# A change to a kernel

A Trainium2 kernel in raw Bass. Each change is traced through the code before it is run; then its result is given, and at the end why.

## The inputs

From the reference program:

~~~python
kernel_name = 'mk_adj_resnorm_d4_adj_r2_62e921'
~~~

The reference program's inputs, by name, type and shape:

~~~text
x: float32 [64, 128, 128]
adj: float32 [64, 128, 128]
L0_gnn_Wq: float32 [128, 128]
L0_gnn_Wk: float32 [128, 128]
L0_gnn_Wv: float32 [128, 128]
L1_gnn_W_l: float32 [128, 128]
L1_gnn_W_r: float32 [128, 128]
L1_gnn_w_attn: float32 [16]
L2_gnn_W1: float32 [256, 128]
L2_gnn_b1: float32 [128]
L2_gnn_W2: float32 [128, 128]
L2_gnn_b2: float32 [128]
L2_gnn_gamma: float32 [128]
L2_gnn_beta: float32 [128]
L3_gnn_weight: float32 [128, 128]
L3_gnn_bias: float32 [128]
~~~

## The kernel

This version passes the check below. Parts that the changes do not touch are left out, as marked.

~~~python
from contextlib import ExitStack
import concourse.bass as bass
from concourse import mybir
F32 = mybir.dt.float32
ALU = mybir.AluOpType
ACT = mybir.ActivationFunctionType
AX = mybir.AxisListType
P = 128
B = 64
HEADS = 8
HF = P // HEADS
SLOPE = 0.2
# ... lines 13 to 16 left out
RT = P // HEADS
NRT = P // RT
RS = 4
TILES = 10
ECAP = TILES * P
CHUNK = 512
CHUNKS = -(-ECAP // CHUNK)
Q = 4
MARK = 2.0 ** 100
LOWEST = -1e35
# ... lines 27 to 31 left out
class Steps:
    def __init__(self, eng, sem, base=0):
        self.eng, self.sem, self.base, self.n = eng, sem, base, 0
    def add(self, instruction):
        instruction.then_inc(self.sem, 1)
        self.n += 1
    def wait(self):
        self.eng.wait_ge(self.sem, self.base + self.n)
def layer0(nc, e):
    c = ExitStack()
    with c:
# ... lines 43 to 56 left out
        top = sb("top", [P, 2, G])
        ex = sb("ex", [P, 2, G, P])
        den = sb("den", [P, 2, G])
        rden = sb("rden", [P, G])
        pr = sb("pr", [P, 2, G, P])
        prT = sb("prT", [P, 2, G, P])
        res = sb("res", [P, G, P])
# ... lines 64 to 84 left out
        with nc.Block() as block:
# ... lines 86 to 135 left out
            def _(act):
                def front(n, b):
# ... lines 138 to 148 left out
                    for g in range(G):
                        act.activation(ex[:, b, g, :], sm[:, b, g, :], ACT.Exp, bias=top[:, b, g:g + 1],
# ... lines 151 to 164 left out
            def _(v):
                def front(n, b):
                    v.wait_ge(x_in[b], 16 * (n - b) + 32)
                    q = Steps(v, seq_f, 6 * n)
# ... lines 169 to 172 left out
                    q.add(v.tensor_scalar(drop[:, :, :], ain[:, b, :, :], 0.0, NEG, ALU.is_equal, ALU.mult))
# ... lines 174 to 179 left out
                    v.tensor_reduce(top[:, b, :], sm[:, b, :, :], AX.X, ALU.max, negate=True).then_inc(top_ok, 1)
# ... lines 181 to 186 left out
                def back(n, b):
                    q = Steps(v, seq_b, 3 * n)
# ... lines 189 to 191 left out
                    q.add(v.reciprocal(rden[:, :], den[:, b, :]))
                    q.wait()
                    for g in range(G):
                        m = v.scalar_tensor_tensor(pr[:, b, g, :], ex[:, b, g, :], rden[:, g:g + 1], ain[:, b, g, :],
                                                   ALU.mult, ALU.add)
                    m.then_inc(pr_ok, 1)
                    v.wait_ge(o_mm, n + 1)
                    v.tensor_tensor(res[:, :, :], grp(bO), xin[:, b, :, :], ALU.add).then_inc(res_ok, 1)
                    v.wait_ge(res_ok, n + 1)
                    q.add(v.tensor_reduce(mean[:, :], res[:, :, :], AX.X, ALU.add))
                    q.wait()
                    q.add(v.tensor_scalar(mean[:, :], mean[:, :], 1.0 / P, None, ALU.mult))
                    q.wait()
                    v.tensor_tensor(cur[:, bass.ds(n * G, G), :], res[:, :, :],
                                    mean[:, :].unsqueeze(2).broadcast_to([P, G, P]), ALU.subtract).then_inc(cen_ok, 1)
                    v.wait_ge(cen_ok, n + 1)
                pipeline(v, front, back)
def prepare(nc, e):
    c = ExitStack()
    with c:
# ... lines 212 to 218 left out
        with nc.Block() as block:
# ... lines 220 to 232 left out
            def _(v):
                q = Steps(v, seq)
                v.wait_ge(sum_mm, 1)
                q.add(v.tensor_copy(e.first[:, :], bank[:, 0:B]))
                q.add(v.tensor_scalar(e.unfirst[:, :], bank[:, 0:B], -1.0, None, ALU.mult))
# ... lines 238 to 241 left out
                q.add(v.tensor_scalar(worst[:, 0:1], worst[:, 0:1], float(ECAP), None, ALU.is_gt))
# ... lines 243 to 248 left out
def packed_buffers(nc, c, tag, slots, row_slots):
# ... lines 250 to 258 left out
    s.after = sb("after", [P, ECAP], BF16)
    s.SI = sb("SI", [P, 4, ECAP], F32R)
    s.SIb = sb("SIb", [P, ECAP], BF16)
    s.SJ = sb("SJ", [P, slots, ECAP], F32R)
# ... lines 263 to 269 left out
    s.res = sb("res", [P, Q, P])
# ... lines 271 to 290 left out
def chunk(k):
    return slice(CHUNK * k, min(CHUNK * (k + 1), ECAP))
# ... lines 293 to 296 left out
def every_step(eng, step, extra):
    step(0, -1, False)
    for pos in range(8):
        step(0, pos, False)
    with eng.Fori(1, B // 8 - 1) as K:
        for pos in range(8):
            step(K, pos, True)
    for n in range(B - 8, B + extra):
        step(n // 8, n % 8, False)
# ... lines 306 to 318 left out
def number_rows(v, e, s, K, pos, late):
    n, b = 8 * K + pos, pos % 2
    q = Steps(v, s.seq_p, n)
# ... lines 322 to 324 left out
    q.add(v.tensor_tensor_scan(s.number[:, :], e.ones[:, :], s.ain[:, b, :], e.first[:, bass.ds(n, 1)], ALU.mult, ALU.add))
# ... lines 326 to 328 left out
    v.tensor_tensor(s.C[:, b, :], s.number[:, :], s.ain[:, b, :], ALU.mult).then_inc(s.c_ok, 1)
# ... lines 330 to 364 left out
        m = pe.matmul(bank[:, P * (j - 4 * k):P * (j - 4 * k) + P], s.SIb[:, P * j:P * j + P], e.identb[:, :],
                      start=True, stop=True)
    m.then_inc(s.s_mm, 1)
def evacuate_rows(act, s, bank, K, pos, k):
    n = 8 * K + pos
    act.wait_ge(s.s_mm, 3 * n + k + 1)
    act.copy(s.SIT[:, pos % s.row_slots, tiles(k).start:tiles(k).stop, :],
             bank[:, 0:width(k)].rearrange("p (j i) -> p j i", i=P)).then_inc(s.sit_ok, 1)
def gather_pairs(pe, s, bank, pos, k):
    w, cs, r = width(k), chunk(k), pos % 4
    pe.matmul(bank[:, 0:w], s.hi[:, 0:P], s.SJ[:, pos % s.slots, cs], start=True, stop=False)
    pe.matmul(bank[:, 0:w], s.lo[:, 0:P], s.SJ[:, pos % s.slots, cs], start=False, stop=False)
    pe.matmul(bank[:, 0:w], s.hi[:, P:2 * P], s.SI[:, r, cs], start=False, stop=False)
    pe.matmul(bank[:, 0:w], s.lo[:, P:2 * P], s.SI[:, r, cs], start=False, stop=True).then_inc(s.u_mm, 1)
def residual(v, e, s, z, i):
    part = e.cur[:, bass.ds(Q * i, Q), :]
    z.add(v.tensor_tensor(part, part, e.rstd[:, bass.ds(Q * i, Q)].unsqueeze(2).broadcast_to([P, Q, P]), ALU.mult))
    z.wait()
    z.add(v.tensor_tensor(s.res[:, :, :], s.res[:, :, :], part, ALU.add))
    z.wait()
def centre(v, e, s, z, i):
    z.add(v.tensor_reduce(s.mean[:, :], s.res[:, :, :], AX.X, ALU.add))
    z.wait()
    z.add(v.tensor_scalar(s.mean[:, :], s.mean[:, :], 1.0 / P, None, ALU.mult))
    z.wait()
    v.tensor_tensor(e.cur[:, bass.ds(Q * i, Q), :], s.res[:, :, :], s.mean[:, :].unsqueeze(2).broadcast_to([P, Q, P]),
                    ALU.subtract).then_inc(s.cen_ok, 1)
def squares(act, e, s, i):
    act.wait_ge(s.cen_ok, i + 1)
    for q in range(Q):
        act.wait_ge(s.sq_ok, Q * i + q + 1)
        act.activation(s.junk[:, :], e.cur[:, Q * i + q, :], ACT.Square,
                       accum_out=e.sqsum[:, bass.ds(Q * i + q, 1)]).then_inc(s.sq_ok, 1)
def layer1_packed(nc, e):
    c = ExitStack()
    with c:
        def sb(name, shape, dt=F32):
            return c.enter_context(nc.sbuf_tensor("b_" + name, shape, dt))
        def sem(name):
            return c.enter_context(nc.semaphore("b_" + name))
        LAG = 6
        W = P + HEADS
        H = Q * HEADS
        s = packed_buffers(nc, c, "b_", 8, 8)
        grs = sb("grs", [P, 8, P])
        t = sb("t", [P, 2, CHUNK])
        vv = sb("vv", [P, 2, CHUNK])
        es = sb("es", [2 * H, ECAP])
        mark = sb("mark", [H, ECAP + 1])
        top = sb("top", [H, ECAP])
        aT = sb("aT", [P, 2, TILES, H])
        wt = sb("wt", [P, 2, TILES, W])
        os = sb("os", [P, 2, Q, W])
        rden = sb("rden", [P, Q, HEADS])
        t_ok = sem("t_ok")
        v_ok = sem("v_ok")
        e_mm = sem("e_mm")
        es_ok = sem("es_ok")
        pad_ok = sem("pad_ok")
        seq_z = sem("seq_z")
        z_ok = sem("z_ok")
        ex_ok = sem("ex_ok")
        at_mm = sem("at_mm")
        at_ok = sem("at_ok")
        g_mm = sem("g_mm")
        w_ok = sem("w_ok")
        wa_ok = sem("wa_ok")
        o_mm = sem("o_mm")
        os_ok = sem("os_ok")
        seq_c = sem("seq_c")
        ring = e.banks[0:3]
        bU = e.banks[3:5]
        bE = e.wide
        def scored(n, inner):
            return inner or 0 <= n < B
        def summed(n, inner):
            return inner or LAG <= n < B + LAG
        def maximised(n, pos, inner):
            return pos % Q == 0 and (inner or Q <= n <= B)
        def softened(n, pos, inner):
# ... lines 445 to 450 stand in the diff
            return 8 // Q * K + (pos - LAG) // Q + 1
        def parity(pos):
            return ((pos - LAG) // Q) % 2
        def pair_bank(pos, k):
            return bU[(pos + k) % 2]
        with nc.Block() as block:
            @block.sync
            def _(sp):
                load_adjacency(sp, e, s)
            @block.gpsimd
            def _(pool):
                pool.memset(s.junk[:, :], 0.0).then_inc(s.sq_ok, 1)
                pool.memset(mark[:, 0:1], 0.0).then_inc(pad_ok, 1)
                pool.memset(mark[:, ECAP:ECAP + 1], 0.0).then_inc(pad_ok, 1)
            @block.tensor
            def _(pe):
                def step(K, pos, inner):
                    n = 8 * K + pos
                    g = n + 1
                    m, ms = n - LAG, (pos - LAG) % 8
                    A, N, S = scored(n, inner), scored(n + 1, inner), summed(n, inner)
                    def gather(k):
                        if inner or 3 * n + k >= 2:
                            pe.wait_ge(v_ok, 3 * n + k - 1)
                        gather_pairs(pe, s, pair_bank(pos, k), pos, k)
                    def score(k):
                        pe.wait_ge(v_ok, 3 * n + k + 1)
                        out = bE[0:2 * H, chunk(k)]
                        pe.matmul(out, e.put_w[:, pos % Q, :], vv[:, (pos + k) % 2, 0:width(k)], start=(pos % Q == 0), stop=False)
                        pe.matmul(out, e.put_m[:, pos % Q, :], s.SI[:, pos % 4, chunk(k)], start=False,
                                  stop=(pos % Q == Q - 1)).then_inc(e_mm, 1)
                    if A:
                        pe.wait_ge(s.lo_ok, n + 1)
                        pe.wait_ge(s.sj_ok, 3 * n + 3)
                        gather(0)
                        if pos % Q == 2 and (inner or n > Q):
                            pe.wait_ge(at_ok, batches(K, pos))
                        gather(1)
                    if inner or 0 <= n < B:
                        pe.wait_ge(s.sit_ok, 3 * n + 3)
                    if S:
                        if inner or m > 0:
                            pe.wait_ge(w_ok, 3 * m)
                            pe.wait_ge(os_ok, m)
                        for k in range(CHUNKS):
                            for j in tiles(k):
                                d = pe.matmul(ring[k][:, P * (j - 4 * k):P * (j - 4 * k) + P],
                                              s.SJ[:, ms, P * j:P * j + P].bitcast(F32), grs[:, ms, :], start=True, stop=True)
                            d.then_inc(g_mm, 1)
                    if A:
                        if pos % Q == 0 and (inner or n > 0):
                            pe.wait_ge(es_ok, batches(K, pos))
                        score(0)
                    if N:
                        pe.wait_ge(s.x_ok, g + 1)
                        if A:
                            pe.wait_ge(v_ok, 3 * n + 2)
                        pe.transpose(pair_bank(pos, 1)[:, 0:P], s.xin[:, (pos + 1) % 2, :], e.ident[:, :]).then_inc(s.xT_mm, 1)
                    if A:
                        gather(2)
                    if N:
                        pe.wait_ge(s.c_ok, g + 1)
                        pe.wait_ge(s.si_ok, g + 1)
                        for k in range(CHUNKS):
                            if S:
                                pe.wait_ge(w_ok, 3 * m + k + 1)
                            number_columns(pe, s, ring[k], pos + 1, k)
                    if A:
                        score(1)
                    if N:
                        pe.wait_ge(s.xT_ok, g + 1)
                        pe.matmul(pair_bank(pos, 1)[:, 0:2 * P], s.xT[:, :], e.WlrT[:, :, :], start=True, stop=True).then_inc(s.p_mm, 1)
                    if A:
                        score(2)
                    if S:
                        pe.wait_ge(w_ok, 3 * m + 3)
                        pe.wait_ge(wa_ok, m + 1)
                        if N:
                            pe.wait_ge(s.sj_ok, 3 * g + 1)
                        for j in range(TILES):
                            d = pe.matmul(ring[0][:, 0:W], s.SIT[:, ms, j, :], wt[:, (pos - LAG) % 2, j, :],
                                          start=(j == 0), stop=(j == TILES - 1))
                        d.then_inc(o_mm, 1)
                    if N:
                        pe.wait_ge(s.sib_ok, g + 1)
                        pe.wait_ge(s.sj_ok, 3 * g + 2)
                        transpose_rows(pe, e, s, ring[1], 0)
                        pe.wait_ge(s.sj_ok, 3 * g + 3)
                        transpose_rows(pe, e, s, ring[2], 1)
                        if S:
                            pe.wait_ge(os_ok, m + 1)
                        transpose_rows(pe, e, s, ring[0], 2)
                    if softened(n, pos, inner):
                        pe.wait_ge(ex_ok, batches(K, pos))
                        if A:
                            pe.wait_ge(v_ok, 3 * n + 3)
                        for j in range(TILES):
# ... lines 548 to 554 stand in the diff
                start_rows(act, e, s, 0, 0, False)
                def step(K, pos, inner):
                    n = 8 * K + pos
                    g = n + 1
                    m = n - LAG
                    i = batches(K, pos)
                    A, N, N2, S = scored(n, inner), scored(n + 1, inner), scored(n + 2, inner), summed(n, inner)
                    def slope(k):
                        act.wait_ge(s.u_mm, 3 * n + k + 1)
# ... lines 564 to 577 stand in the diff
                        if inner or m >= 2:
                            act.wait_ge(o_mm, m - 1)
                        act.copy(wt[:, (pos - LAG) % 2, :, P:W],
                                 aT[:, parity(pos), :, HEADS * q:HEADS * (q + 1)]).then_inc(wa_ok, 1)
                    if N:
                        shorten_rows(act, s, K, pos + 1, inner or g >= 1)
                        act.wait_ge(s.xT_mm, g + 1)
# ... lines 585 to 590 stand in the diff
                        act.wait_ge(s.p_mm, g + 1)
                        if inner or g >= 1:
                            act.wait_ge(s.u_mm, 3 * g)
                        act.copy(s.hi[:, :], pair_bank(pos, 1)[:, 0:2 * P]).then_inc(s.hi_ok, 1)
                        if inner or g >= 8:
                            act.wait_ge(g_mm, 3 * g - 21)
                        act.copy(grs[:, (pos + 1) % 8, :], pair_bank(pos, 1)[:, P:2 * P]).then_inc(s.hi_ok, 1)
                    if N2:
                        normalise_x(act, e, s, K, pos + 2, inner or n >= 0)
                    if softened(n, pos, inner):
                        act.wait_ge(z_ok, i)
                        act.activation(top[:, :], top[:, :], ACT.Exp).then_inc(ex_ok, 1)
                    if S:
                        act.wait_ge(o_mm, m + 1)
                        if (pos - LAG) % Q == 0 and (inner or m >= 2 * Q):
                            act.wait_ge(s.cen_ok, i - 2)
                        act.copy(os[:, parity(pos), (pos - LAG) % Q, :], ring[0][:, 0:W]).then_inc(os_ok, 1)
                    if N:
                        if inner or g >= 8:
                            act.wait_ge(o_mm, g - 7)
                        for k in range(CHUNKS):
                            evacuate_rows(act, s, ring[(k + 1) % 3], K, pos + 1, k)
                    if softened(n, pos, inner):
# ... lines 614 to 622 stand in the diff
                select_rows(v, e, s, 0, 0, False)
                def step(K, pos, inner):
                    n = 8 * K + pos
                    g = n + 1
                    m, q, b = n - LAG, (pos - LAG) % Q, (pos - LAG) % 2
                    i = batches(K, pos)
                    A, N, N2, S = scored(n, inner), scored(n + 1, inner), scored(n + 2, inner), summed(n, inner)
                    def bend(k):
                        v.wait_ge(t_ok, 3 * n + k + 1)
                        if inner or 3 * n + k >= 2:
# ... lines 633 to 638 stand in the diff
                        bend(0)
                        bend(1)
                    if S:
                        v.wait_ge(at_ok, softmaxes(K, pos))
                        if inner or m >= 2:
                            v.wait_ge(o_mm, m - 1)
                        for k in range(CHUNKS):
                            r = len(tiles(k))
                            v.wait_ge(g_mm, 3 * m + k + 1)
                            att = aT[:, parity(pos), 4 * k:4 * k + r, HEADS * q:HEADS * (q + 1)]
# ... lines 649 to 664 stand in the diff
                        number_edges(v, e, s, ring, K, pos + 1)
                        split_low(v, s, pair_bank(pos, 1), K, pos + 1, inner or g >= 1, 2)
                    if N2:
                        select_rows(v, e, s, K, pos + 2, inner or n + 2 >= 4)
                    if maximised(n, pos, inner):
                        v.wait_ge(es_ok, i)
                        v.wait_ge(pad_ok, 2)
                        z.add(v.tensor_tensor(mark[:, 1:ECAP], es[H:2 * H, 1:ECAP], es[H:2 * H, 0:ECAP - 1], ALU.subtract))
                        z.wait()
                        if inner or n > Q:
                            v.wait_ge(at_mm, i - 1)
                        z.add(v.tensor_tensor_scan(top[:, :], mark[:, 0:ECAP], es[0:H, :], LOWEST, ALU.add, ALU.max))
                    if finished(n, pos, inner):
                        part = os[:, (pos // Q) % 2, :, :]
                        z = Steps(v, seq_c, 7 * (i - 2))
                        v.wait_ge(os_ok, n - LAG)
                        z.add(v.reciprocal(rden[:, :, :], part[:, :, P:W]))
                        z.wait()
                        z.add(v.tensor_tensor(s.res[:, :, :].rearrange("p q (h f) -> p q h f", h=HEADS),
                                              part[:, :, 0:P].rearrange("p q (h f) -> p q h f", h=HEADS),
# ... lines 685 to 694 stand in the diff
        def sb(name, shape, dt=F32):
            return c.enter_context(nc.sbuf_tensor("c_" + name, shape, dt))
        def sem(name):
            return c.enter_context(nc.semaphore("c_" + name))
        s = packed_buffers(nc, c, "c_", 2, 4)
        h = sb("h", [P, 2, CHUNK])
        ysq = sb("ysq", [P, 2, CHUNK])
        var = sb("var", [P, 2, 4])
        z = sb("z", [P, 2, TILES, P])
        bb = sb("bb", [P, Q, P])
        h_ok = sem("h_ok")
        y_mm = sem("y_mm")
        ysq_ok = sem("ysq_ok")
        sum_ok = sem("sum_ok")
        root_ok = sem("root_ok")
        inv_ok = sem("inv_ok")
        z_ok = sem("z_ok")
        o_mm = sem("o_mm")
        o_read = sem("o_read")
        seq_c = sem("seq_c")
        ring = e.banks[0:3]
        bU = e.banks[3:5]
        bY = e.banks[5:7]
        bO = e.banks[7]
        def gathered(n, inner):
            return inner or 0 <= n < B
        def summed(n, inner):
            return inner or 1 <= n <= B
        def finished(n, pos, inner):
            return pos % Q == 1 and (inner or n > Q)
        def batches(K, pos):
            return 8 // Q * K + pos // Q
        def pair_bank(pos, k):
            return bU[(pos + k) % 2]
        with nc.Block() as block:
            @block.sync
            def _(sp):
                load_adjacency(sp, e, s)
            @block.gpsimd
            def _(pool):
                pool.memset(s.junk[:, :], 0.0).then_inc(s.sq_ok, 1)
            @block.tensor
            def _(pe):
                def step(K, pos, inner):
                    n = 8 * K + pos
                    g = n + 1
                    A, N, S = gathered(n, inner), gathered(n + 1, inner), summed(n, inner)
                    def gather(k):
                        if inner or 3 * n + k >= 2:
                            pe.wait_ge(h_ok, 3 * n + k - 1)
                        gather_pairs(pe, s, pair_bank(pos, k), pos, k)
                    def mlp(k):
                        b = (pos + k) % 2
                        pe.wait_ge(h_ok, 3 * n + k + 1)
                        if inner or 3 * n + k >= 2:
                            pe.wait_ge(z_ok, 3 * n + k - 1)
                        for j in tiles(k):
                            a = P * (j - 4 * k)
                            pe.matmul(bY[b][:, a:a + P], e.ones3[:, :], e.b2x[:, :], start=True, stop=False)
                            d = pe.matmul(bY[b][:, a:a + P], h[:, b, a:a + P], e.W2c[:, :], start=False, stop=True)
                        d.then_inc(y_mm, 1)
                    if A:
                        pe.wait_ge(s.lo_ok, n + 1)
                        gather(0)
                        gather(1)
                    if N:
                        pe.wait_ge(s.c_ok, g + 1)
                        pe.wait_ge(s.si_ok, g + 1)
                        if A:
                            pe.wait_ge(s.sit_ok, 3 * g)
                        for k in range(CHUNKS):
                            number_columns(pe, s, ring[k], pos + 1, k)
                    if A:
                        mlp(0)
                    if N:
                        pe.wait_ge(s.x_ok, g + 1)
                        if A:
                            pe.wait_ge(h_ok, 3 * n + 2)
                        pe.transpose(pair_bank(pos, 1)[:, 0:P], s.xin[:, (pos + 1) % 2, :], e.ident[:, :]).then_inc(s.xT_mm, 1)
                    if A:
# ... lines 775 to 793 left out
                    if A:
                        mlp(2)
                every_step(pe, step, 2)
            @block.scalar
            def _(act):
                normalise_x(act, e, s, 0, 0, False)
                start_rows(act, e, s, 0, 0, False)
                def step(K, pos, inner):
                    n = 8 * K + pos
                    g = n + 1
                    A, N, N2 = gathered(n, inner), gathered(n + 1, inner), gathered(n + 2, inner)
# ... lines 805 to 822 left out
                    if A:
# ... lines 824 to 827 left out
                    if A:
# ... lines 829 to 832 left out
                    if A:
# ... lines 834 to 841 left out
                    if A:
# ... lines 843 to 851 left out
                    if A:
                        square(2)
                        root(2)
                    if finished(n, pos, inner):
                        squares(act, e, s, batches(K, pos) - 1)
                every_step(act, step, 2)
            @block.vector
            def _(v):
                number_rows(v, e, s, 0, 0, False)
                select_rows(v, e, s, 0, 0, False)
                def step(K, pos, inner):
                    n = 8 * K + pos
                    g = n + 1
                    A, N, N2 = gathered(n, inner), gathered(n + 1, inner), gathered(n + 2, inner)
# ... lines 866 to 872 left out
                    def scale(k):
                        r, b = len(tiles(k)), (pos + k) % 2
                        v.wait_ge(root_ok, 3 * n + k + 1)
                        v.reciprocal(var[:, b, 0:r], var[:, b, 0:r]).then_inc(inv_ok, 1)
                        v.wait_ge(inv_ok, 3 * n + k + 1)
                        v.tensor_tensor(z[:, pos % 2, 4 * k:4 * k + r, :], bY[b][:, 0:width(k)].rearrange("p (j f) -> p j f", f=P),
                                        var[:, b, 0:r].unsqueeze(2).broadcast_to([P, r, P]), ALU.mult).then_inc(z_ok, 1)
                    done = finished(n, pos, inner)
                    if done:
                        i = batches(K, pos) - 1
                        q = Steps(v, seq_c, 6 * i)
                        v.wait_ge(o_mm, n - 1)
                        v.tensor_tensor(s.res[:, :, :], bO[:, :].rearrange("p (q f) -> p q f", f=P),
                                        e.gam[:, :].unsqueeze(1).broadcast_to([P, Q, P]), ALU.mult).then_inc(o_read, 1)
# ... lines 887 to 890 left out
                    if A:
# ... lines 892 to 896 left out
                    if A:
# ... lines 898 to 901 left out
                    if A:
# ... lines 903 to 905 left out
                    if A:
                        total(2)
                        scale(2)
                    if done:
                        q.add(v.tensor_tensor(bb[:, :, :], e.bet[:, :].unsqueeze(1).broadcast_to([P, Q, P]),
                                              e.deg[:, 0, bass.ds(Q * i, Q)].unsqueeze(2).broadcast_to([P, Q, P]), ALU.mult))
                        q.wait()
                        v.wait_ge(o_read, i + 1)
                        q.add(v.tensor_tensor(s.res[:, :, :], s.res[:, :, :], bb[:, :, :], ALU.add))
                        q.wait()
                        residual(v, e, s, q, i)
                        centre(v, e, s, q, i)
                every_step(v, step, 2)
class Masks:
    pass
def dense_masks(nc, c, e):
# ... lines 922 to 924 left out
    m.Wpad = sb("Wpad", [P, 2 * P - HEADS])
    m.Rep = sb("Rep", [P, P, HEADS])
    m.RepT = sb("RepT", [P, NRT, P])
    m.diag = sb("diag", [P, P])
    hselT = sb("hselT", [HEADS, P])
    rep8 = sb("rep8", [HEADS, P])
# ... lines 931 to 933 left out
    with nc.Block() as block:
        @block.gpsimd
        def _(pool):
# ... lines 937 to 940 left out
            pool.affine_select(out=m.Rep[:, :, :], in_=m.Rep[:, :, :], compare_op=ALU.not_equal, fill=1.0,
                               base=0, pattern=[[-1, P], [0, HEADS]], channel_multiplier=1).then_inc(masks, 1)
            pool.affine_select(out=m.RepT[:, :, :], in_=m.RepT[:, :, :], compare_op=ALU.is_ge, fill=0.0,
                               base=0, pattern=[[P, NRT], [-HEADS, P]], channel_multiplier=1).then_inc(masks, 1)
            pool.wait_ge(masks, 5)
            pool.affine_select(out=m.RepT[:, :, :], in_=m.RepT[:, :, :], compare_op=ALU.is_ge, fill=0.0,
                               base=HEADS - 1, pattern=[[-P, NRT], [HEADS, P]], channel_multiplier=-1).then_inc(masks, 1)
        @block.tensor
        def _(pe):
            pe.transpose(banks[1][0:HEADS, 0:P], e.hsel[:, :], e.ident[:, :]).then_inc(heads_mm, 1)
# ... lines 951 to 953 left out
        def _(v):
            v.wait_ge(masks, 3)
            v.tensor_scalar(m.Wpad[:, P - HEADS:P], e.hsel[:, :], e.wcol[:, 0:1], None, ALU.mult)
            v.tensor_copy(rep8[:, :].rearrange("k (r h) -> k r h", h=HEADS),
                          e.ident[0:HEADS, 0:HEADS].unsqueeze(1).broadcast_to([HEADS, RT, HEADS])).then_inc(made, 1)
            v.wait_ge(heads_mm, 1)
            v.tensor_copy(hselT[:, :], banks[1][0:HEADS, 0:P]).then_inc(made, 1)
# ... lines 961 to 964 left out
def layer1_dense(nc, e):
    c = ExitStack()
    with c:
# ... lines 968 to 982 left out
        top = sb("top", [P, 1])
# ... lines 984 to 987 left out
        res = sb("res", [P, P])
# ... lines 989 to 998 left out
        with nc.Block() as block:
# ... lines 1000 to 1006 left out
            def _(pe):
                with pe.Fori(0, B) as n:
# ... lines 1009 to 1016 left out
                    for t in range(NRT):
# ... lines 1018 to 1020 left out
                        for k in range(RT // RS):
                            s = NS * n + (RT // RS) * t + k
                            pe.wait_ge(lk_ok, s + 1)
                            for r in range(RS):
                                row = RS * k + r
                                w = masks.Wpad[:, P - HEADS - HEADS * row:2 * P - HEADS - HEADS * row]
# ... lines 1027 to 1035 left out
            def _(act):
                with act.Fori(0, B) as n:
# ... lines 1038 to 1043 left out
                    for t in range(NRT):
                        m = NRT * n + t
                        act.wait_ge(top_ok, m + 1)
                        act.activation(ex[:, :], sc[:, :], ACT.Exp, bias=top[:, 0:1], accum_out=den[:, 0:1]).then_inc(ex_ok, 1)
# ... lines 1048 to 1053 left out
            def _(v):
                with v.Fori(0, B) as n:
# ... lines 1056 to 1058 left out
                    for t in range(NRT):
                        m = NRT * n + t
                        for k in range(RT // RS):
                            s = NS * n + (RT // RS) * t + k
                            q = Steps(v, seq_s, s)
# ... lines 1064 to 1073 left out
                            v.scalar_tensor_tensor(lk[:, b, :, :], u[:, b, :, :], SLOPE, u[:, b, :, :],
                                                   ALU.mult, ALU.max).then_inc(lk_ok, 1)
                        q = Steps(v, seq_t, 5 * m)
# ... lines 1077 to 1079 left out
                        q.add(v.tensor_scalar(drop[:, :], arep[:, :], 0.0, NEG, ALU.is_equal, ALU.mult))
                        v.wait_ge(lk_used, NS * n + (RT // RS) * (t + 1))
                        q.add(v.tensor_tensor(sc[:, :], bE[:, 0:P], arep[:, :], ALU.mult))
# ... lines 1083 to 1085 left out
                        v.tensor_reduce(top[:, :], sc[:, :], AX.X, ALU.max, negate=True).then_inc(top_ok, 1)
                        v.wait_ge(ex_ok, m + 1)
                        q.add(v.reciprocal(den[:, :], den[:, :]))
                        q.wait()
                        v.tensor_scalar(ex[:, :], ex[:, :], den[:, 0:1], None, ALU.mult).then_inc(a_ok, 1)
                        v.wait_ge(o_mm, m + 1)
                        v.tensor_tensor(od[:, :], bO[:, 0:P], masks.diag[:, :], ALU.mult).then_inc(od_ok, 1)
                    v.wait_ge(out_mm, NRT * (n + 1))
                    q = Steps(v, seq_x, 5 * n)
                    q.add(v.tensor_copy(res[:, :], bZ[:, 0:P]))
                    q.wait()
                    q.add(v.scalar_tensor_tensor(res[:, :], res[:, :], SLOPE, res[:, :], ALU.mult, ALU.max))
                    q.wait()
                    q.add(v.tensor_tensor(res[:, :], res[:, :], xin[:, :], ALU.add))
                    q.wait()
                    q.add(v.tensor_reduce(mean[:, :], res[:, :], AX.X, ALU.add))
                    q.wait()
                    q.add(v.tensor_scalar(mean[:, :], mean[:, :], 1.0 / P, None, ALU.mult))
                    q.wait()
                    v.tensor_scalar(cur[:, n, :], res[:, :], mean[:, 0:1], None, ALU.subtract).then_inc(cen_ok, 1)
                    v.wait_ge(cen_ok, n + 1)
def layer2_dense(nc, e):
    c = ExitStack()
    with c:
# ... lines 1110 to 1126 left out
        res = sb("res", [P, P])
        mean = sb("mean", [P, 1])
        junk = sb("junk", [P, P])
        (a_in, x_ok, xT_mm, xT_ok, g_mm, h1_ok, h_ok, y_mm, y_ok, ysq_ok, var_ok, cf_root, cf_ok, aT_ok, z_mm, zT_ok,
         zt_mm, cen_ok, sq_ok, seq_c, seq_x) = (sem(k) for k in (
             "a_in", "x_ok", "xT_mm", "xT_ok", "g_mm", "h1_ok", "h_ok", "y_mm", "y_ok", "ysq_ok", "var_ok", "cf_root",
             "cf_ok", "aT_ok", "z_mm", "zT_ok", "zt_mm", "cen_ok", "sq_ok", "seq_c", "seq_x"))
# ... lines 1134 to 1136 left out
        with nc.Block() as block:
# ... lines 1138 to 1187 left out
            def _(v):
                with v.Fori(0, B) as n:
# ... lines 1190 to 1197 left out
                    def evacuate(k):
                        v.wait_ge(y_mm, NS * n + k + 1)
                        v.tensor_tensor(y[:, RS * k:RS * k + RS, :], bY[k % 2][:, :].rearrange("p (r f) -> p r f", r=RS),
                                        e.b2c[:, :].unsqueeze(1).broadcast_to([P, RS, P]), ALU.add).then_inc(y_ok, 1)
# ... lines 1202 to 1215 left out
                    q = Steps(v, seq_c, n)
                    v.wait_ge(cf_root, n + 1)
                    q.add(v.reciprocal(cf[:, :], cf[:, :]))
                    q.wait()
                    v.wait_ge(aT_ok, n + 1)
                    v.tensor_tensor(cf[:, :], cf[:, :], aT[:, :], ALU.mult).then_inc(cf_ok, 1)
                    q = Steps(v, seq_x, 6 * n)
                    q.add(v.tensor_reduce(asum[:, :], ain[:, :], AX.X, ALU.add))
                    q.wait()
                    q.add(v.scalar_tensor_tensor(bb[:, :], e.bet[:, :], asum[:, 0:1], xin[:, :], ALU.mult, ALU.add))
                    v.wait_ge(zt_mm, n + 1)
                    q.add(v.tensor_tensor(res[:, :], bZT[:, 0:P], e.gam[:, :], ALU.mult))
                    q.wait()
                    q.add(v.tensor_tensor(res[:, :], res[:, :], bb[:, :], ALU.add))
                    q.wait()
                    q.add(v.tensor_reduce(mean[:, :], res[:, :], AX.X, ALU.add))
                    q.wait()
                    q.add(v.tensor_scalar(mean[:, :], mean[:, :], 1.0 / P, None, ALU.mult))
                    q.wait()
                    v.tensor_scalar(cur[:, n, :], res[:, :], mean[:, 0:1], None, ALU.subtract).then_inc(cen_ok, 1)
                    v.wait_ge(cen_ok, n + 1)
def layer3(nc, e):
    c = ExitStack()
    with c:
# ... lines 1240 to 1250 left out
        res = sb("res", [P, G, P])
# ... lines 1252 to 1270 left out
        with nc.Block() as block:
# ... lines 1272 to 1328 left out
            def _(v):
                def front(n, b):
                    q = Steps(v, seq_f, 5 * n)
                    v.wait_ge(a_in[b], 8 * (n - b) + 16)
                    v.tensor_tensor(ain[:, b, :, :], ain[:, b, :, :],
                                    ident[:, :].unsqueeze(1).broadcast_to([P, G, P]), ALU.add).then_inc(self_ok, 1)
# ... lines 1335 to 1341 left out
                    q.add(v.tensor_scalar(nz[:, b, :], nz[:, b, :], -1.0, 1.0, ALU.mult, ALU.add))
                    q.add(v.reciprocal(dg[:, b, :], dg[:, b, :]))
                    q.wait()
                    q.add(v.tensor_tensor(dg[:, b, :], dg[:, b, :], nz[:, b, :], ALU.mult))
# ... lines 1346 to 1348 left out
                    v.tensor_tensor(xd[:, b, :, :], cur[:, bass.ds(n * G, G), :],
                                    dg[:, b, :].unsqueeze(2).broadcast_to([P, G, P]), ALU.mult).then_inc(xd_ok, 1)
                def back(n, b):
                    q = Steps(v, seq_b, 4 * n)
                    v.wait_ge(o_mm, n + 1)
                    q.add(v.tensor_tensor(res[:, :, :], grp(bO), dg[:, b, :].unsqueeze(2).broadcast_to([P, G, P]),
                                          ALU.mult))
                    q.wait()
                    v.tensor_tensor(res[:, :, :], res[:, :, :], cur[:, bass.ds(n * G, G), :], ALU.add).then_inc(res_ok, 1)
                    v.wait_ge(res_ok, n + 1)
                    q.add(v.tensor_tensor(res[:, :, :], res[:, :, :],
                                          e.bia[:, :].unsqueeze(1).broadcast_to([P, G, P]), ALU.add))
                    q.wait()
                    q.add(v.tensor_reduce(mean[:, :], res[:, :, :], AX.X, ALU.add))
                    q.wait()
                    q.add(v.tensor_scalar(mean[:, :], mean[:, :], 1.0 / P, None, ALU.mult))
                    q.wait()
                    v.tensor_tensor(cur[:, bass.ds(n * G, G), :], res[:, :, :],
                                    mean[:, :].unsqueeze(2).broadcast_to([P, G, P]), ALU.subtract).then_inc(cen_ok, 1)
                    v.wait_ge(cen_ok, n + 1)
                pipeline(v, front, back)
def roots(nc, e, tag):
    c = ExitStack()
    with c:
        root_ok, rstd_ok = (c.enter_context(nc.semaphore(tag + k)) for k in ("root_ok", "rstd_ok"))
        with nc.Block() as block:
# ... lines 1375 to 1379 left out
            def _(v):
                v.wait_ge(root_ok, 1)
                v.reciprocal(e.rstd[:, :], e.rstd[:, :]).then_inc(rstd_ok, 1)
# ... lines 1383 to 1392 left out
def normalise(nc, e, tag, last=False):
    c = ExitStack()
    with c:
        root_ok, rstd_ok, scaled, stored = (c.enter_context(nc.semaphore(tag + k)) for k in (
            "root_ok", "rstd_ok", "scaled", "stored"))
        with nc.Block() as block:
# ... lines 1399 to 1403 left out
            def _(v):
                v.wait_ge(root_ok, 1)
                v.reciprocal(e.rstd[:, :], e.rstd[:, :]).then_inc(rstd_ok, 1)
                v.wait_ge(rstd_ok, 1)
                with v.Fori(0, NG) as n:
                    part = e.cur[:, bass.ds(n * G, G), :]
                    v.tensor_tensor(part, part, e.rstd[:, bass.ds(n * G, G)].unsqueeze(2).broadcast_to([P, G, P]),
                                    ALU.mult).then_inc(scaled, 1)
# ... lines 1412 to 1425 left out
def adjacency_stack(nc, x, adj, Wq, Wk, Wv, W_l, W_r, w_attn, W1, b1, W2, b2, gamma, beta,
                    weight, bias, out, mode=None, tag=3):
    ctx = ExitStack()
    with ctx:
# ... lines 1430 to 1454 left out
        hsel = sb("hsel", [P, HEADS])
        wcol = sb("wcol", [P, 1])
        WlrT = sb("WlrT", [P, 2, P])
        put_w = sb("put_w", [P, Q, 2 * Q * HEADS])
        put_m = sb("put_m", [P, Q, 2 * Q * HEADS], F32R)
# ... lines 1460 to 1462 left out
        number1 = sb("number1", [P, ECAP])
# ... lines 1464 to 1471 left out
        with ExitStack() as c0:
# ... lines 1473 to 1481 left out
            zero = c0.enter_context(nc.sbuf_tensor("zero", [P, Q * 2 * Q * HEADS], F32))
# ... lines 1483 to 1485 left out
            with nc.Block() as block:
                @block.sync
                def _(sp):
# ... lines 1489 to 1497 left out
                    for h in range(HEADS):
                        sp.dma_start(wcol[HF * h:HF * (h + 1), :],
                                     w_attn.rearrange("(f a) -> f a", a=1)).then_inc(weights_in, 16)
                NW = 16 * (14 + HEADS)
                @block.gpsimd
                def _(pool):
# ... lines 1504 to 1516 left out
                    pool.affine_select(out=hsel[:, :], in_=hsel[:, :], compare_op=ALU.is_ge, fill=0.0,
                                       base=0, pattern=[[-HF, HEADS]], channel_multiplier=1).then_inc(masks, 1)
                    pool.wait_ge(masks, 11)
                    pool.affine_select(out=hsel[:, :], in_=hsel[:, :], compare_op=ALU.is_ge, fill=0.0,
                                       base=HF - 1, pattern=[[HF, HEADS]], channel_multiplier=-1).then_inc(masks, 1)
# ... lines 1522 to 1530 left out
                def _(v):
                    q = Steps(v, w_seq)
# ... lines 1533 to 1535 left out
                    v.tensor_scalar(M[:, :], banks[0][:, 0:P], float(P) ** -0.5, None, ALU.mult)
# ... lines 1537 to 1539 left out
                    q.add(v.tensor_tensor_scan(number1[:, :], number1[:, :], number1[:, :], 0.0, ALU.mult, ALU.add))
# ... lines 1541 to 1544 left out
                    q.add(v.tensor_scalar(mk[:, :], mk[:, :], MARK, None, ALU.mult))
                    q.wait()
                    H = Q * HEADS
                    for k in range(Q):
                        q.add(v.tensor_scalar(put_w[:, k, HEADS * k:HEADS * (k + 1)], hsel[:, :], wcol[:, 0:1], None, ALU.mult))
                        q.add(v.tensor_copy(put_m[:, k, H + HEADS * k:H + HEADS * (k + 1)], mk[:, :].broadcast_to([P, HEADS])))
# ... lines 1551 to 1553 left out
                    q.add(v.tensor_scalar(rmean[:, :], rmean[:, :], -1.0 / P, None, ALU.mult))
# ... lines 1555 to 1568 left out
                    q.add(v.tensor_scalar(pick[:, 0, :], bh[0:3, 0, :], ident[0:3, 0:1], None, ALU.mult))
                    q.wait()
                    for k in (1, 2):
                        q.add(v.scalar_tensor_tensor(pick[:, k, :], bh[0:3, k, :], ident[0:3, k:k + 1], pick[:, k - 1, :],
                                                     ALU.mult, ALU.add))
# ... lines 1574 to 1667 left out
~~~

## The check

Each version is built for the chip and then run in the instruction-level simulator with its race detector on. The run must end, and the outputs must be finite and agree with the reference within bounds. A version can fail by a data race, a semaphore race, a deadlock, NaN or inf, wrong values, a read of memory that it has not written, or a refusal by the build. The simulator fills memory that was never written with NaN and refuses most reads of bytes that still belong to an earlier tile.

## Change 1, to the kernel above

~~~diff
--- before.py
+++ after.py
@@ -445,6 +445,8 @@
             return pos % Q == 1 and (inner or Q < n <= B + 1)
         def finished(n, pos, inner):
             return pos % Q == 2 and (inner or n >= Q + LAG)
+        def centred(n, pos, inner):
+            return pos % Q == 3 and (inner or n >= Q + LAG)
         def batches(K, pos):
             return 8 // Q * K + pos // Q
         def softmaxes(K, pos):
@@ -548,7 +550,7 @@
                             d = pe.matmul(pair_bank(pos, 2)[:, H * j:H * j + H], top[:, P * j:P * j + P], e.ident[0:H, 0:H],
                                           start=True, stop=True)
                         d.then_inc(at_mm, 1)
-                every_step(pe, step, LAG + 3)
+                every_step(pe, step, LAG + 4)
             @block.scalar
             def _(act):
                 normalise_x(act, e, s, 0, 0, False)
@@ -564,14 +566,14 @@
                         if inner or 3 * n + k >= 2:
                             act.wait_ge(v_ok, 3 * n + k - 1)
                         act.mul(t[:, (pos + k) % 2, 0:width(k)], pair_bank(pos, k)[:, 0:width(k)], SLOPE).then_inc(t_ok, 1)
+                    if A:
+                        slope(0)
+                        slope(1)
                     if maximised(n, pos, inner):
                         act.wait_ge(e_mm, 3 * n)
                         if inner or n > Q:
                             act.wait_ge(z_ok, i - 1)
                         act.copy(es[:, :], bE[0:2 * H, 0:ECAP]).then_inc(es_ok, 1)
-                    if A:
-                        slope(0)
-                        slope(1)
                     if S:
                         q = (pos - LAG) % Q
                         act.wait_ge(at_ok, softmaxes(K, pos))
@@ -585,6 +587,8 @@
                         act.copy(s.xT[:, :], pair_bank(pos, 1)[:, 0:P]).then_inc(s.xT_ok, 1)
                     if A:
                         slope(2)
+                    if centred(n, pos, inner):
+                        squares(act, e, s, i - 2)
                     if N2:
                         start_rows(act, e, s, K, pos + 2, True)
                     if N:
@@ -614,9 +618,7 @@
                         act.wait_ge(at_mm, i)
                         act.copy(aT[:, (pos // Q + 1) % 2, :, :],
                                  pair_bank(pos, 2)[:, 0:TILES * H].rearrange("p (j c) -> p j c", c=H)).then_inc(at_ok, 1)
-                    if finished(n, pos, inner):
-                        squares(act, e, s, i - 2)
-                every_step(act, step, LAG + 3)
+                every_step(act, step, LAG + 4)
             @block.vector
             def _(v):
                 number_rows(v, e, s, 0, 0, False)
@@ -633,6 +635,12 @@
                             v.wait_ge(e_mm, 3 * n + k - 1)
                         w, b = width(k), (pos + k) % 2
                         v.tensor_tensor(vv[:, b, 0:w], bU[b][:, 0:w], t[:, b, 0:w], ALU.max).then_inc(v_ok, 1)
+                    z = Steps(v, seq_z, 3 * (i - 1))
+                    if softened(n, pos, inner):
+                        z.n = 2
+                        z.wait()
+                        z.add(v.tensor_tensor_scan(top[:, ECAP - 1::-1], mark[:, ECAP:0:-1], top[:, ECAP - 1::-1],
+                                                   LOWEST, ALU.add, ALU.max))
                     if N2:
                         number_rows(v, e, s, K, pos + 2, inner or n >= 0)
                     if A:
@@ -649,16 +657,11 @@
                             v.tensor_tensor(wt[:, b, 4 * k:4 * k + r, 0:P].rearrange("p r (h f) -> p r h f", h=HEADS),
                                             ring[k][:, 0:P * r].rearrange("p (r h f) -> p r h f", r=r, h=HEADS),
                                             att.unsqueeze(3).broadcast_to([P, r, HEADS, HF]), ALU.mult).then_inc(w_ok, 1)
-                    if A:
-                        bend(2)
-                    z = Steps(v, seq_z, 3 * (i - 1))
                     if softened(n, pos, inner):
-                        z.n = 2
-                        z.wait()
-                        z.add(v.tensor_tensor_scan(top[:, ECAP - 1::-1], mark[:, ECAP:0:-1], top[:, ECAP - 1::-1],
-                                                   LOWEST, ALU.add, ALU.max))
                         z.wait()
                         v.tensor_tensor(top[:, :], es[0:H, :], top[:, :], ALU.subtract).then_inc(z_ok, 1)
+                    if A:
+                        bend(2)
                     if N:
                         if inner or g >= 8:
                             v.wait_ge(g_mm, 3 * g - 21)
@@ -685,10 +688,13 @@
                                               rden[:, :, :].unsqueeze(3).broadcast_to([P, Q, HEADS, HF]), ALU.mult))
                         z.wait()
                         z.add(v.scalar_tensor_tensor(s.res[:, :, :], s.res[:, :, :], SLOPE, s.res[:, :, :], ALU.mult, ALU.max))
+                    if centred(n, pos, inner):
+                        z = Steps(v, seq_c, 7 * (i - 2))
+                        z.n = 3
                         z.wait()
                         residual(v, e, s, z, i - 2)
                         centre(v, e, s, z, i - 2)
-                every_step(v, step, LAG + 3)
+                every_step(v, step, LAG + 4)
 def layer2_packed(nc, e):
     c = ExitStack()
     with c:
~~~

### Trace

1. Hunks, in diff order.
 - A new predicate `centred` is true at `pos % Q == 3` when `inner or n >= Q + LAG`.
 - The PE trip count goes from `LAG + 3` to `LAG + 4`.
 - ACT: `slope(0)` and `slope(1)` now precede the `es` copy. This touches `t`, banks `bU`, `bE`, and semaphores `t_ok`, `es_ok`.
 - ACT: `squares(act, e, s, i - 2)` moves from the end of the `finished` step to the middle of the `centred` step, after `slope(2)`. It waits on `cen_ok`. ACT now also uses `LAG + 4`.
 - Vector: the reverse scan on `top` moves up after `bend(1)`, and the subtraction with `z_ok` moves before `bend(2)`. `seq_z` is touched.
 - Vector: `residual` and `centre` move to the end of the `centred` step with a fresh `Steps` at `z.n = 3`. `s.res`, `e.cur`, `seq_c` and `cen_ok` are touched, and the trip count changes.

2. Predicate and trips. `every_step` runs n = -1, then 0..7, then K = 1..6 (n = 8..55), then n = 56..B+extra-1. With extra 10 the last n is 73. `finished` holds at n = 10, 14, ..., 70, which is 16 times. `centred` holds at n = 11, 15, ..., 71, also 16 times. At n = 11, K = 1 and pos = 3, so i = 2 + 0 = 2 and i - 2 = 0. At n = 71, K = 8 and pos = 7, so i = 17 and i - 2 = 15. At n = -1 the remainder is 3, but -1 >= 10 is false. The added n = 73 has pos 1, `softened` stops at 65 and `summed` stops at 69, so it is empty. All 16 batches are covered.

3. Do the `seq_c` numbers still agree? The `finished` block adds three: reciprocal, multiply, and the max with SLOPE. `residual` adds two and `centre` adds two, which makes 7. The new object has base 7 * (i - 2) and `z.n = 3`, so its first wait is for 3, 10, and so on. It is met by the three increments one step earlier. `s.res` is next written in `finished` at n = 14, after the same engine's centring at n = 11. Within `centre`, the final subtraction reads `s.res` and signals only `cen_ok`. The next write of `s.res` is a whole batch away, behind `v.wait_ge(os_ok, n - LAG)` at n = 14, with os_ok >= 8. On ACT, the `os` copy for m = 8 is preceded by `act.wait_ge(s.cen_ok, i - 2)` at n = 14, i = 3, so cen_ok >= 1. That orders the subtraction before the overwrite.

4. Do `slope(0)` and `slope(1)` before the `es` copy form a cycle at n = 8? `slope(1)` needs u_mm >= 3n+2 = 26, from PE `gather(1)`, and v_ok >= 24 from the previous step. PE issues `gather(1)` before `pe.wait_ge(es_ok, batches(K, pos))` and `score(0)`. `bend(0)` and `bend(1)` wait for e_mm up to 3n = 24, which are scores of step 7. None of these needs the new `es`. The `es` copy itself waits for e_mm >= 24, and the scores of step 8, which restart the accumulation in `bE`, come after es_ok. No cycle arises here.

5. The softmax hunk at n = 5, i = 1. `z` has base 0 and n = 2, and waits for the forward scan of step 4, which brought `seq_z` to 2. The reverse scan reads `mark`, written before that forward scan, and makes the count 3. The later `z.wait()` demands 3 before the subtraction that increments `z_ok`. Nothing that stands between them on Vector writes `top`. At n = 8 the same `z` object starts at base 3(2-1) = 3 with n = 0 for `maximised`, as the count requires. `es` is overwritten only after `act.wait_ge(z_ok, i - 1)`, so the subtraction's read is protected. `bend(2)` now follows the subtraction, whose inputs need nothing from `slope(2)`. This closes too.

6. Now `squares` on ACT. In step n = 11, ACT runs `slope(2)`, then `squares(act, e, s, 0)`, whose first line is `act.wait_ge(s.cen_ok, i + 1)`, that is cen_ok >= 1. The only increment of `s.cen_ok` for batch 0 is in `centre(v, e, s, z, 0)`, the last thing Vector does in its step 11. Does Vector need anything that ACT issues after `squares` in step 11?

7. Before `centred`, Vector's step 11 runs `number_edges(... pos + 1)`, `split_low(v, s, pair_bank(pos, 1), K, pos + 1, inner or g >= 1, 2)` and `select_rows(... pos + 2 ...)`. `number_edges` depends on PE `number_columns` for row 12, which PE can reach. `split_low` handles row g = 12. It reads the projection bank and must produce `s.lo`, the remainder next to `s.hi`. Row 12's `s.hi` is written by `act.copy(s.hi[:, :], pair_bank(pos, 1)[:, 0:2 * P]).then_inc(s.hi_ok, 1)`, under `if N`, which stands after `squares` in ACT's step 11.

8. The body of `split_low` is left out, so its wait is not printed. What do the printed lines show? ACT makes two `hi_ok` increments per row, matching the last argument 2. The PE's `gather_pairs` reads `s.hi` behind only `pe.wait_ge(s.lo_ok, n + 1)`. No printed PE line waits on `hi_ok`. The ordering of the `hi` copy before the gathers therefore likely runs through Vector's split, which consumes `hi`. Row 12 then needs hi_ok of about 2 * 13 = 26 (or 25 for the first copy). ACT has made 24 by the end of its step 10.

9. The cycle at n = 11: ACT holds at cen_ok >= 1 and has not issued the row 12 `hi` copy. Vector holds in `split_low` for that copy and has not reached `centre`. The ACT queue is strict FIFO by the Trainium skill's PSUM page, so the later copy cannot pass the waiting instruction. PE cannot help either: it runs out at the next gather, `pe.wait_ge(s.lo_ok, 13)`. Before the change, `squares` was last in ACT's step, behind both copies, so this dependence was absent.

10. Could an earlier step supply cen_ok? Batch 0 is centred nowhere else, because the `finished` block now stops after the `scalar_tensor_tensor`. The initial value is 0. At n = 71 there is no N and the cycle would be absent, but n = 11 is met first, and the loop body is the same for each K.

11. Weighing: the scans, slopes, counters and trip count close. The misplaced `squares` wait is independent of timing and is met in the second batch group, at the first `centred` step. The only unseen piece is the wait inside `split_low`, which the use of `hi` and `lo_ok` implies strongly. The forecast is a hang between ACT and Vector in the packed layer 1.

Verdict before the run: it deadlocks (chance of passing: 4 in 100).

### Result

The version deadlocked.

~~~text
DeadlockException: Deadlock detected!
simulate(): machine quiescent with 9 timeline(s) still parked — deadlock:
  Core 0: DVE waits for ACT, ACT waits for DVE.
  The program has branches, so an instruction said to be still to come may never run.
  Core 0: DVE is stuck at I-7171 (EventSemaphore, just before kernel.py:353): b_hi_ok (Sem144) is 24 and must be >= 26. ACT I-5601 (TensorCopy, kernel.py:598) adds 1 on each pass of its loop, and ACT is stuck in that loop at I-13571; 29 more instructions would add to it.
  Core 0: ACT is stuck at I-13571 (FusedRegOps, just before kernel.py:396): b_cen_ok (Sem147) is 0 and must be >= 1. DVE I-7211 (TensorTensor, kernel.py:390) would add 1, but comes 15 instructions after I-7171, where DVE is stuck; 5 more instructions would add to it.
  Core 0: PL is stuck at I-7982 (EventSemaphore, just after kernel.py:466): barrier_Pool_Activation_PE_DVE_SP_gather (Sem96) is 0 and must be >= 4. SP I-7979 (Drain) would add 1, but comes 7 instructions after I-13549, where SP is stuck; 23 more instructions would add to it.
  Core 0: SP is stuck at I-13549 (FusedRegOps, just before kernel.py:312): b_c_ok (Sem135) is 14 and must be >= 15. DVE I-6843 (TensorTensor, kernel.py:329) adds 1 on each pass of its loop, and DVE is stuck in that loop at I-7171; 13 more instructions would add to it.
  Core 0: PE is stuck at I-4097 (Matmult, kernel.py:365): b_os_ok (Sem163) is 5 and must be >= 6. ACT I-5619 (Ten
~~~

## Trying a fix

Step 9 found this cycle: DVE needs b_hi_ok 26 and sees 24, while ACT needs b_cen_ok 1 and sees 0. PE's cut line, b_os_ok 5 of 6, follows from ACT's stop. `squares` must follow everything ACT owes step 11, so the step's end suits.

~~~diff
--- before.py
+++ after.py
@@ -588,6 +588,4 @@
                     if A:
                         slope(2)
-                    if centred(n, pos, inner):
-                        squares(act, e, s, i - 2)
                     if N2:
                         start_rows(act, e, s, K, pos + 2, True)
@@ -619,4 +617,6 @@
                         act.copy(aT[:, (pos // Q + 1) % 2, :, :],
                                  pair_bank(pos, 2)[:, 0:TILES * H].rearrange("p (j c) -> p j c", c=H)).then_inc(at_ok, 1)
+                    if centred(n, pos, inner):
+                        squares(act, e, s, i - 2)
                 every_step(act, step, LAG + 4)
             @block.vector
~~~

ACT now issues both `hi_ok` increments, the `os` copy and the evacuations before it waits for `cen_ok`, so DVE can reach `centre`. Reuse of `s.res` at n = 14 stays ordered: `os_ok` 8 counts copies through m = 7, issued at n = 13 after ACT's `cen_ok` wait at n = 11. The moved scan and `bend(2)` have not run past this point, so a hidden fault there is possible, but their counts agree. Chance of passing: 90 in 100.

The patched version passed the check.

The run confirms that the cycle is gone and that no second fault hid behind it; the patched version was not run on a chip. The patch cures the fault but gives up the change's mid-step place for `squares`. "`squares` must follow everything ACT owes step 11" is too strong: DVE's line lacks only the two `hi_ok` increments. Whether `select_rows`, which DVE runs between `split_low` and `centre`, needs more of ACT cannot be read here, because its body is left out. No run tested the moved scan, `bend(2)` or `LAG + 4` alone.

## Why change 1 failed

The rule is in-order issue on ACT and on DVE: a wait holds back every increment that stands behind it on its engine. It comes from the placement of the waits in the code and from the strict FIFO queues of the Trainium skill's PSUM page. Before the change, both copies into `s.hi` and `grs` stood ahead of `squares`, which protected these lines. Nothing in this depends on the checker, so a chip would hang too.

The trace in hindsight. The forecast before the first run was right, and steps 6 to 9 decided it.

Step 1 is false on the reverse scan, which it puts "after `bend(1)`": the diff puts it before `number_rows`, and so before `bend(0)`.

Step 8 is false in "behind only": `pe.wait_ge(s.sj_ok, 3 * n + 3)` and the `v_ok` wait in `gather` stand before `gather_pairs` too. The forecast does not need the "only", because the failing run shows DVE's wait on `hi_ok`.

Step 9 is false on PE: "it runs out at the next gather, `pe.wait_ge(s.lo_ok, 13)`". PE stops earlier, in step 11, on `pe.wait_ge(os_ok, m + 1)` with m = 5.

Step 3 closes on a wrong line. Its "That orders the subtraction before the overwrite" relies on the `os` copy for m = 8, but that copy makes `os_ok` 9, while Vector waits only for 8. The order comes from the m = 7 copy, which ACT issues at n = 13, after `squares` has waited for `cen_ok` >= 1. The patched version keeps that order.

Steps 7 and 8 rested on the left-out body of `split_low`; the failing run bears out a wait on `hi_ok`, for 26 and not 25.

To carry over. When a wait or the increment that it awaits is moved (here `squares` went about half a step later on ACT and `centre` a whole step later on DVE), list the increments that the waiting engine issues after the wait. Check that none of them is needed, directly or through another engine, before the awaited increment is made.
